# A change to a kernel

A Trainium2 kernel in raw Bass. Each change is traced through the code before it is run; then its result is given, and at the end why.

## The inputs

From the reference program:

~~~python
kernel_name = 'mk_audio_tower_d2_tok_audfeat256_r4_a3af2e'
~~~

The reference program's inputs, by name, type and shape:

~~~text
x: float32 [16, 750, 128]
L0_tok_filt: float32 [8, 128]
L0_tok_W_k: float32 [1024, 64]
L0_tok_b_k: float32 [64]
L0_attn_Wi: float32 [256, 64]
L0_attn_bi: float32 [256]
L0_attn_Wo: float32 [64, 256]
L0_attn_bo: float32 [64]
L0_attn_params_log: float32 [3, 128]
L0_ffn_Wq_pk: float32 [64, 512]
L0_ffn_pk_keys: float32 [2, 64, 8, 32]
L0_ffn_Wq: float32 [64, 512]
L0_ffn_keys_table: float32 [32768, 64]
L0_ffn_values_table: float32 [32768, 64]
L0_ffn_Wo: float32 [512, 64]
L1_attn_rotations: float32 [1, 64, 4, 4]
L1_attn_norm1_g: float32 [64]
L1_attn_norm1_b: float32 [64]
L1_attn_q_w: float32 [64, 64]
L1_attn_kv_w: float32 [64, 128]
L1_attn_norm2_g: float32 [64]
L1_attn_norm2_b: float32 [64]
L1_attn_fc1_w: float32 [64, 256]
L1_attn_fc1_b: float32 [256]
L1_attn_fc2_w: float32 [256, 64]
L1_attn_fc2_b: float32 [64]
L1_ffn_gate_w: float32 [64, 16]
L1_ffn_gate_b: float32 [16]
L1_ffn_w1: float32 [16, 64, 128]
L1_ffn_b1: float32 [16, 128]
L1_ffn_w2: float32 [16, 128, 64]
L1_ffn_b2: float32 [16, 64]
L1_ffn_gamma: float32 [64]
L1_ffn_beta: float32 [64]
~~~

## The kernel

This version passes the check below. Parts that the changes do not touch are left out, as marked.

~~~python
import math
from contextlib import ExitStack
import numpy as np
import concourse.bass as bass
from concourse import mybir
ALU = mybir.AluOpType
ACT = mybir.ActivationFunctionType
AX = mybir.AxisListType
F32 = mybir.dt.float32
I32 = mybir.dt.int32
U32 = mybir.dt.uint32
P = 128
D_IN = 128
C = 64
TAPS = 8
NST = 128
HEADS = 8
NKEY = 64
TOPK = 16
HASHES, BUCKETS = 4, 8
M_LSH = HASHES * BUCKETS
DH_LSH = C // HEADS
DFF = 4 * C
EXPERTS, FEXP = 16, 128
# ... lines 25 to 29 left out
CAND_LEN = [TOPK // (a + 1) for a in range(TOPK)]
CAND_OFF = [sum(CAND_LEN[:a]) for a in range(TOPK)]
NCAND = sum(CAND_LEN)
CAND_RUNS = []
for _a, _n in enumerate(CAND_LEN):
    if CAND_RUNS and CAND_RUNS[-1][2] == _n:
# ... lines 36 to 41 stand in the diff
        self.sem, self.per, self.b, self.n = sem, per, 0, 0
    def begin(self, b):
        self.b, self.n = b, 0
    def up(self):
        self.n += 1
        return 1
    def now(self):
        return self.b * self.per + self.n
    def end(self):
        assert self.n == self.per, (self.n, self.per)
def audio_tower(nc, x, filt, w_k, b_k, wi_t, bi, wo_t, bo, lru_log, wqpk_t, keys_t, wq, kv_rows, wo_pk,
                rot, n1g, n1b, q_w, kv_w, n2g, n2b, fc1_w, fc1_b, fc2_w, fc2_b,
                gate_w, gate_b, w1, b1, w2, b2, gamma, beta, out, h1_dram, n1t_dram):
    B, L, _ = x.shape
    N = L - TAPS
    NT = -(-N // P)
    NP_ = NT * P
# ... lines 59 to 64 stand in the diff
            return ctx.enter_context(nc.sbuf_tensor(name, shape, dt))
        ps = ctx.enter_context(nc.psum_tensor("ps", [P, 8 * 512], F32))
        def bank(i, n, rows=P, off=0):
            return ps[0:rows, i * 512 + off:i * 512 + off + n]
        ident = sb("ident", [P, P])
        causal = sb("causal", [P, P])
        ones_row = sb("ones_row", [1, P])
# ... lines 72 to 96 left out
        fc2_s = sb("fc2_s", [P, 2, C])
        fc2b_row = sb("fc2b_row", [1, C])
        gate_aug = sb("gate_aug", [C + 1, EXPERTS])
        w1_aug = sb("w1_aug", [C + 1, EXPERTS, FEXP])
        w2_s = sb("w2_s", [P, EXPERTS, C])
        b2_row = sb("b2_row", [1, EXPERTS, C])
        iota_c = sb("iota_c", [P, NCAND])
        iota_e = sb("iota_e", [P, EXPERTS])
        rank8 = sb("rank8", [P, BUCKETS])
        head_base = sb("head_base", [P, HEADS])
        valid = sb("valid", [P, NT])
        xrow = sb("xrow", [P, NT, D_IN])
        xt = sb("xt", [P, NP_ + TAPS])
# ... lines 110 to 118 left out
        tif = sb("tif", [P, 2 * HEADS, TOPK])
        cs = sb("cs", [P, HEADS, NCAND])
        ci = sb("ci", [P, HEADS, NCAND])
# ... lines 122 to 125 left out
        fpf = sb("fpf", [P, HEADS, TOPK])
        fsum = sb("fsum", [P, 2, HEADS])
        row_i = sb("row_i", [P, NT, HEADS * TOPK], U32)
        row_w = sb("row_w", [P, NT, HEADS * TOPK])
# ... lines 130 to 133 left out
        ring = sb("ring", [P, RING, TOPK, 2 * C])
        kv = sb("kv", [P, NT, 2, HEADS, C])
# ... lines 136 to 151 left out
        ln2 = sb("ln2", [P, 4, NT])
# ... lines 153 to 166 left out
        hexp = probt
        gl = sb("gl", [P, NT, EXPERTS])
        gtop = sb("gtop", [P, NT, 8])
        gidx = sb("gidx", [P, NT, 8], U32)
        gidf = sb("gidf", [P, NT, 8])
        gw = sb("gw", [P, 4, NT])
        coef = sb("coef", [P, NT, EXPERTS])
        coef2 = sb("coef2", [P, NT, EXPERTS])
        moe = on[:, 0:NT * C].rearrange("p (t c) -> p t c", c=C)
        sq2 = ot[:, :, :].rearrange("p g n -> p (g n)")[:, 0:NT * C].rearrange("p (t c) -> p t c", c=C)
        outb = sb("outb", [P, NT, C])
        rises = {}
        def sem(name, rise=None):
            rises[name] = rise
            return ctx.enter_context(nc.semaphore(name))
# ... lines 182 to 198 left out
        sims_used = sem("sims_used", NT)
# ... lines 200 to 206 stand in the diff
        c_loaded = sem("c_loaded", 32)
# ... lines 208 to 246 left out
        gsoft_out = sem("gsoft_out", 1)
        e_hid = sem("e_hid", EXPERTS)
        e_relu = sem("e_relu", EXPERTS)
        e_out = sem("e_out", EXPERTS)
        e_used = sem("e_used", EXPERTS)
        out_ready = sem("out_ready", 1)
        out_stored = sem("out_stored", 32)
# ... lines 254 to 260 stand in the diff
        set_vec, set_act, set_pe, set_pool = sem("set_vec"), sem("set_act"), sem("set_pe"), sem("set_pool")
        gate_pe, gate_pool, gate_vec = sem("gate_pe"), sem("gate_pool"), sem("gate_vec")
        def at(s, b, n):
            return b * rises[s.name] + n
        def after(s, b):
            return at(s, b, rises[s.name])
        def apart(e, count, b):
            if not isinstance(b, int):
                e.sem_inc(count, 1)
        block = ctx.enter_context(nc.Block())
        def is_first(b):
# ... lines 272 to 293 stand in the diff
                    turn_of(i)
            if B > 1:
                turn_of(B - 1, ahead=False)
            turn_of(B, ahead=False, gather=False)
        weights = [
# ... lines 299 to 306 left out
            (n1gb[:, 0, :], n1g.to_broadcast([P, C])), (n1gb[:, 1, :], n1b.to_broadcast([P, C])),
            (n2gb[:, 0, :], n2g.to_broadcast([P, C])), (n2gb[:, 1, :], n2b.to_broadcast([P, C])),
            (ngb[:, 0, :], gamma.to_broadcast([P, C])), (ngb[:, 1, :], beta.to_broadcast([P, C])),
            (rot_s[:, :], rot), (qw_s[:, :], q_w), (kvw_s[:, :], kv_w), (fc1_s[:, :], fc1_w),
            (fc1b_c[:, :], fc1_b),
            (fc2_s[:, :, :], fc2_w.rearrange("(g p) c -> p g c", p=P)), (fc2b_row[:, :], fc2_b),
            (gate_aug[0:C, :], gate_w), (gate_aug[C:C + 1, :], gate_b),
            (w1_aug[0:C, :, :], w1.rearrange("e h f -> h e f")), (w1_aug[C:C + 1, :, :], b1),
            (w2_s[:, :, :], w2.rearrange("e f h -> f e h")), (b2_row[:, :, :], b2),
        ]
        ALL_W = 16 * len(weights)
        @block.sync
        def _(sp):
# ... lines 320 to 373 left out
        def _(pool):
            g = nc.gpsimd
            n = [0]
            def one(ins):
                ins.then_inc(set_pool, 1)
                n[0] += 1
            one(g.memset(ident[:, :], 1.0))
            one(g.memset(causal[:, :], 0.0))
            one(g.memset(head_mask[:, :], 1.0))
            one(g.memset(v_mask[:, :, :], 1.0))
# ... lines 384 to 390 stand in the diff
            one(g.iota(rank8[:, :], pattern=[[-1, BUCKETS]], base=BUCKETS, channel_multiplier=0,
                       allow_small_or_imprecise_dtypes=True))
            one(g.iota(head_base[:, :], pattern=[[NKEY * NKEY, HEADS]], base=0, channel_multiplier=0,
                       allow_small_or_imprecise_dtypes=True))
            pool.wait_ge(set_pool, n[0])
            one(g.affine_select(out=ident[:, :], in_=ident[:, :], compare_op=ALU.is_equal, fill=0.0, base=0,
                                pattern=[[-1, P]], channel_multiplier=1))
            one(g.affine_select(out=causal[:, :], in_=causal[:, :], compare_op=ALU.is_ge, fill=NEG, base=0,
                                pattern=[[-1, P]], channel_multiplier=1))
            one(g.affine_select(out=head_mask[:, :], in_=head_mask[:, :], compare_op=ALU.is_ge, fill=0.0, base=0,
                                pattern=[[-DH_LSH, HEADS]], channel_multiplier=1))
            one(g.affine_select(out=v_mask[:, :, :].rearrange("p g (h d) -> p g h d", d=DH_LSH),
                                in_=v_mask[:, :, :].rearrange("p g (h d) -> p g h d", d=DH_LSH),
                                compare_op=ALU.is_ge, fill=0.0, base=0,
                                pattern=[[P, 2], [-M_LSH, HEADS], [0, DH_LSH]], channel_multiplier=1))
            one(g.affine_select(out=valid[:, :], in_=valid[:, :], compare_op=ALU.is_ge, fill=0.0, base=N - 1,
                                pattern=[[-P, NT]], channel_multiplier=-1))
            pool.wait_ge(set_pool, n[0])
            one(g.affine_select(out=head_mask[:, :], in_=head_mask[:, :], compare_op=ALU.is_ge, fill=0.0,
                                base=DH_LSH - 1, pattern=[[DH_LSH, HEADS]], channel_multiplier=-1))
            one(g.affine_select(out=v_mask[:, :, :].rearrange("p g (h d) -> p g h d", d=DH_LSH),
                                in_=v_mask[:, :, :].rearrange("p g (h d) -> p g h d", d=DH_LSH),
                                compare_op=ALU.is_ge, fill=0.0, base=M_LSH - 1,
                                pattern=[[-P, 2], [M_LSH, HEADS], [0, DH_LSH]], channel_multiplier=-1))
# ... lines 415 to 417 left out
            def body(b):
                for t in range(NT):
                    rows = P if t < NT - 1 else TAIL
                    pool.wait_ge(rows_ready, at(rows_ready, b, t + 1))
# ... lines 422 to 428 stand in the diff
                            g.indirect_dma_start(ring[0:rows, slot, r, :], None, kv_rows,
                                                 bass.IndirectOffsetOnAxis(ap=row_i[0:rows, t, j:j + 1], axis=0)
                                                 ).then_inc(gathered[slot], 16)
# ... lines 432 to 436 left out
        def _(act):
            a = nc.scalar
            act.wait_ge(set_vec, SET_ANGLE)
            a.activation(sin_t[:, :], sin_t[:, :], ACT.Sin, scale=6.2831845).then_inc(set_act, 1)
            a.activation(cos_t[:, :], cos_t[:, :], ACT.Sin, scale=6.2831845).then_inc(set_act, 1)
            act.wait_ge(set_pe, 2)
            a.activation(w_sim[:, :], bank(0, 1024, C), ACT.Copy).then_inc(set_act, 1)
            def copy_turned(turned, copied, dst, rows, b, base=0):
                act.wait_ge(turned, at(turned, b, base + 1))
                a.activation(dst[0:rows, 0:512], bank(0, 512, rows), ACT.Copy).then_inc(copied, 1)
                act.wait_ge(turned, at(turned, b, base + 2))
                a.activation(dst[0:rows, 512:NP_], bank(1, NP_ - 512, rows), ACT.Copy).then_inc(copied, 1)
            def take_root(i, buf, b, n):
                act.wait_ge(std[i], at(std[i], b, n))
                a.activation(buf[:, 2, :], buf[:, 1, :], ACT.Sqrt).then_inc(root[i], 1)
            def stage_a(b):
                copy_turned(x_turned, xt_ready, xt, P, b)
                act.wait_ge(conv_done, after(conv_done, b))
                a.activation(h0[:, :, :].rearrange("p t c -> p (t c)"), bank(2, NT * C), ACT.Relu
                             ).then_inc(h0_ready, 1)
                take_root(0, lnv, b, 1)
                copy_turned(z_turned, zt_ready, zt, C, b)
                take_root(1, lnv, b, 1)
                if not is_first(b):
                    act.wait_ge(a_stored, after(a_stored, b - 1))
                copy_turned(n1_turned, n1t_ready, n1t, C, b)
# ... lines 463 to 468 stand in the diff
                    a.activation(kt[:, :, t * P:(t + 1) * P],
                                 bank(t % 2, 512).rearrange("p (g n) -> p g n", g=HEADS // 2),
                                 ACT.Copy).then_inc(kt_ready, 1)
                a.activation(v[:, :, :, :].rearrange("p t h c -> p t (h c)"),
                             kv[:, :, 1, :, :].rearrange("p t h c -> p t (h c)"),
                             ACT.Copy).then_inc(v_ready, 1)
            def attention(b, i):
                n = (i + 1) * P
                act.wait_ge(q_done, at(q_done, b, i + 1))
                a.activation(qt[:, :, :].rearrange("p g n -> p (g n)"), bank(0, 512), ACT.Copy,
                             scale=C ** -0.5).then_inc(qt_ready, 1)
# ... lines 480 to 497 left out
            def lsh_a(b):
# ... lines 499 to 502 left out
                a.activation(rpt[:, :], bank(5, M_LSH, C + 1), ACT.Copy).then_inc(rpt_ready, 1)
# ... lines 504 to 506 left out
                a.activation(lqt[0:C, :].rearrange("c (g n) -> c g n", g=2),
                             ps[0:C, 1024:2048].rearrange("c (g n) -> c g n", g=2)[:, :, 0:HALF],
                             ACT.Copy, scale=DH_LSH ** -0.5).then_inc(lqt_ready, 1)
            def lsh_b(b):
                for t in range(NT):
# ... lines 512 to 514 left out
                    a.activation(probt[:, 0, 0:2 * P], bank(0, 2 * P), ACT.Copy).then_inc(lpt_ready, 1)
            def mlp(b):
                take_root(2, ln2, b, 3)
                copy_turned(lt_turned, lt_ready, lt, C, b, 2)
                for f in range(2):
                    act.wait_ge(fc1_done, at(fc1_done, b, f + 1))
                    a.activation(hidden[:, f, :].rearrange("p (g n) -> p g n", g=2),
                                 ps[:, 1024 * (1 + f):1024 * (2 + f)].rearrange("p (g n) -> p g n", g=2)[:, :, 0:HALF],
                                 ACT.Gelu, bias=fc1b_c[:, f:f + 1]).then_inc(hid_ready, 1)
            def moe_a(b):
                take_root(2, ln2, b, 4)
                copy_turned(lt_turned, lt_ready, lt, C, b, 4)
                act.wait_ge(gsoft_in, after(gsoft_in, b))
                a.activation(gw[:, 1, :], gw[:, 0, :], ACT.Exp).then_inc(gsoft_out, 1)
            def moe_b(b):
                for e in range(EXPERTS):
                    act.wait_ge(e_hid, at(e_hid, b, e + 1))
                    if e >= 2:
                        act.wait_ge(e_out, at(e_out, b, e - 1))
                    k = 2 + 2 * (e % 2)
                    a.activation(hexp[:, e % 2, :].rearrange("p (g n) -> p g n", g=2),
                                 ps[:, 512 * k:512 * (k + 2)].rearrange("p (g n) -> p g n", g=2)[:, :, 0:HALF],
                                 ACT.Relu).then_inc(e_relu, 1)
                take_root(2, ln2, b, 5)
            def rest(b, t):
                if t == 0:
                    attention(b, 0)
                    attention(b, 1)
                    attention(b, 2)
                elif t == 1:
                    attention(b, 3)
                    attention(b, 4)
                elif t == 2:
                    attention(b, 5)
# ... lines 549 to 560 stand in the diff
            pe.wait_ge(set_pool, SET_POOL)
            pe.wait_ge(w_loaded, ALL_W)
            pe.wait_ge(set_vec, SET_VEC - 1)
            wqb = ring[0:32, 0, 0:8, :].rearrange("p a b -> p (a b)")
# ... lines 565 to 577 left out
            def stage_a(b):
                pe.wait_ge(x_loaded, after(x_loaded, b))
                apart(pe, gate_pe, b)
                turn(lambda t: xrow[:, t, :], P, x_turned)
                pe.wait_ge(xt_ready, after(xt_ready, b))
                apart(pe, gate_pe, b)
                for t in range(NT):
                    o = bank(2, C, P, t * C)
                    for f in range(TAPS):
                        mm(o, xt[:, t * P + f:t * P + f + P], wc[:, f, :], start=(f == 0), stop=False)
                    last = mm(o, ones_row[:, :], bk_row[:, :], start=False, stop=True)
                last.then_inc(conv_done, 1)
                pe.wait_ge(z_ready, after(z_ready, b))
                apart(pe, gate_pe, b)
                turn(lambda t: z[:, t, :], C, z_turned)
                pe.wait_ge(zt_ready, after(zt_ready, b))
                apart(pe, gate_pe, b)
                for r in range(2):
                    for c in range(2):
                        last = mm(bank(2 + 2 * r + c, HALF), wi_aug[:, r * NST:(r + 1) * NST],
                                  zt[:, c * HALF:(c + 1) * HALF], start=True, stop=True)
                last.then_inc(u_done, 1)
                pe.wait_ge(y_ready, after(y_ready, b))
                apart(pe, gate_pe, b)
                for t in range(NT):
                    o = bank(2, C, P, t * C)
                    for r in range(2):
                        mm(o, wide[:, r, t * P:(t + 1) * P], wo_g[:, r, :], start=(r == 0), stop=False)
                    last = mm(o, ones_row[:, :], bo_row[:, :], start=False, stop=True)
                last.then_inc(lru_done, 1)
                pe.wait_ge(n1_ready, after(n1_ready, b))
                apart(pe, gate_pe, b)
                turn(lambda t: z[:, t, :], C, n1_turned)
                pe.wait_ge(n1t_ready, after(n1t_ready, b))
                apart(pe, gate_pe, b)
            def topk(b, t):
                for p in range(2):
                    last = mm(bank(4 + p, 512), n1t[:, t * P:(t + 1) * P], w_sim[:, p * 512:(p + 1) * 512],
                              start=True, stop=True)
                last.then_inc(sims_done, 1)
                pe.wait_ge(sims_used, at(sims_used, b, t + 1))
# ... lines 619 to 625 stand in the diff
                        apart(pe, gate_pe, b)
                    for g in range(HEADS // 2):
                        last = nc.tensor.transpose(bank(t % 2, P, P, g * P), kv[:, t, 0, 2 * g:2 * g + 2, :].rearrange("p h c -> p (h c)"),
                                                   ident[:, :])
                    last.then_inc(k_turned, 1)
                pe.wait_ge(kt_ready, after(kt_ready, b))
                apart(pe, gate_pe, b)
            def attention(b, i):
                n = (i + 1) * P
                if i == 0:
# ... lines 636 to 641 left out
                    pe.wait_ge(v_ready, after(v_ready, b))
# ... lines 643 to 760 left out
            def mlp(b):
                pe.wait_ge(y2_ready, after(y2_ready, b))
                apart(pe, gate_pe, b)
                turn(lambda t: tmp[:, t, :], C, lt_turned)
                pe.wait_ge(lt_ready, at(lt_ready, b, 4))
                apart(pe, gate_pe, b)
                for f in range(2):
                    for c in range(2):
                        last = mm(bank(2 + 2 * f + c, HALF), fc1_s[:, f * P:(f + 1) * P],
                                  lt[0:C, c * HALF:(c + 1) * HALF], start=True, stop=True)
                    last.then_inc(fc1_done, 1)
                pe.wait_ge(hid_ready, after(hid_ready, b))
                apart(pe, gate_pe, b)
                for t in range(NT):
                    for f in range(2):
                        mm(bank(6, C, P, t * C), hidden[:, f, t * P:(t + 1) * P], fc2_s[:, f, :],
                           start=(f == 0), stop=False)
                    last = mm(bank(6, C, P, t * C), ones_row[:, :], fc2b_row[:, :], start=False, stop=True)
                last.then_inc(fc2_done, 1)
# ... lines 780 to 789 left out
            def moe_b(b):
# ... lines 791 to 799 left out
                for e in range(EXPERTS):
# ... lines 801 to 807 left out
                    if e >= 2:
                        pe.wait_ge(e_used, at(e_used, b, e - 1))
                        apart(pe, gate_pe, b)
                    for t in range(NT):
                        o = bank(6 + e % 2, C, P, t * C)
                        mm(o, hexp[:, e % 2, t * P:(t + 1) * P], w2_s[:, e, :], start=True, stop=False)
                        last = mm(o, ones_row[:, :], b2_row[:, e, :], start=False, stop=True)
                    last.then_inc(e_out, 1)
            def rest(b, t):
                if t == 0:
                    attention(b, 0)
                    attention(b, 1)
                    attention(b, 2)
                elif t == 1:
                    attention(b, 3)
                    attention(b, 4)
                elif t == 2:
                    attention(b, 5)
# ... lines 826 to 835 stand in the diff
        def _(dve):
            vv = nc.vector
            TT, TS, STT = vv.tensor_tensor, vv.tensor_scalar, vv.scalar_tensor_tensor
# ... lines 839 to 912 left out
            first(vv.memset(ring[:, 0, :, :], 0.0))
            dve.wait_ge(set_act, 2)
            for s in ring_free:
# ... lines 916 to 922 stand in the diff
                dve.wait_ge(st.sem, st.now())
                TS(buf[:, 0, :], buf[:, 0, :], -1.0 / C, None, ALU.mult).then_inc(st.sem, st.up())
                dve.wait_ge(st.sem, st.now())
                TT(xo, x_in, buf[:, 0, :].unsqueeze(2).to_broadcast([P, NT, C]), ALU.add).then_inc(st.sem, st.up())
# ... lines 927 to 929 left out
                vv.tensor_reduce(buf[:, 1, :], sq, AX.X, ALU.add).then_inc(st.sem, st.up())
                dve.wait_ge(st.sem, st.now())
                TS(buf[:, 1, :], buf[:, 1, :], 1.0 / C, EPS, ALU.mult, ALU.add).then_inc(std[i], 1)
# ... lines 933 to 936 left out
            def stage_a(b):
# ... lines 938 to 949 left out
                TT(halves(w[4]), ui, cos_h, ALU.mult).then_inc(vec_a, va.up())
                TT(halves(w[5]), ur, sin_h, ALU.mult).then_inc(vec_a, va.up())
                dve.wait_ge(vec_a, va.now())
                TT(w[2], w[2], w[3], ALU.add).then_inc(vec_a, va.up())
                TT(w[4], w[4], w[5], ALU.subtract).then_inc(vec_a, va.up())
                dve.wait_ge(vec_a, va.now())
                decay = lam[:, 3:4].to_broadcast([P, NP_])
                vv.tensor_tensor_scan(w[3], decay, w[2], 0.0, ALU.mult, ALU.add).then_inc(vec_a, va.up())
                vv.tensor_tensor_scan(w[5], decay, w[4], 0.0, ALU.mult, ALU.add).then_inc(vec_a, va.up())
                dve.wait_ge(vec_a, va.now())
                TT(w[0], w[3], cos_t[:, :], ALU.mult).then_inc(vec_a, va.up())
                TT(w[2], w[5], sin_t[:, :], ALU.mult).then_inc(vec_a, va.up())
                TT(w[1], w[3], sin_t[:, :], ALU.mult).then_inc(vec_a, va.up())
                TT(w[4], w[5], cos_t[:, :], ALU.mult).then_inc(vec_a, va.up())
                dve.wait_ge(vec_a, va.now())
                TT(w[0], w[0], w[2], ALU.subtract).then_inc(vec_a, va.up())
# ... lines 966 to 971 left out
                dve.wait_ge(h1_ready, after(h1_ready, b))
                norm(va, h1a[:, :, :], z[:, :, :], sq, lnv, 1, 1, b).then_inc(n1_ready, 1)
                va.end()
            def topk(b, t):
                if t == 0:
                    vt.begin(b)
                dve.wait_ge(sims_done, at(sims_done, b, t + 1))
                apart(dve, gate_vec, b)
                sims = [bank(4, NKEY, P, g * NKEY) for g in range(2 * HEADS)]
                for g in range(2 * HEADS):
                    vv.max(tv[:, g, 0:8], sims[g]).then_inc(vec_t, vt.up())
                dve.wait_ge(vec_t, vt.now())
                apart(dve, gate_vec, b)
                for g in range(2 * HEADS):
                    vv.max_index(ti[:, g, 0:8], tv[:, g, 0:8], sims[g]).then_inc(vec_t, vt.up())
                for g in range(2 * HEADS):
                    ins = vv.match_replace(trest[:, g, :], tv[:, g, 0:8], sims[g], LOWEST)
                    if g < 2 * HEADS - 1:
                        ins.then_inc(vec_t, vt.up())
# ... lines 991 to 993 left out
                for g in range(2 * HEADS):
                    vv.max(tv[:, g, 8:16], trest[:, g, :]).then_inc(vec_t, vt.up())
                dve.wait_ge(vec_t, vt.now())
                apart(dve, gate_vec, b)
                for g in range(2 * HEADS):
                    vv.max_index(ti[:, g, 8:16], tv[:, g, 8:16], trest[:, g, :]).then_inc(vec_t, vt.up())
# ... lines 1000 to 1008 stand in the diff
                        off = CAND_OFF[a0]
                        TT(dst[:, :, off:off + na * ln].rearrange("p h (a l) -> p h a l", l=ln),
                                   src[:, 0:HEADS, a0:a0 + na].unsqueeze(3).to_broadcast([P, HEADS, na, ln]),
                                   src[:, HEADS:2 * HEADS, 0:ln].unsqueeze(2).to_broadcast([P, HEADS, na, ln]),
                                   ALU.add).then_inc(vec_t, vt.up())
                dve.wait_ge(vec_t, vt.now())
                apart(dve, gate_vec, b)
                for h in range(HEADS):
                    vv.max(fs[:, h, 0:8], cs[:, h, :]).then_inc(vec_t, vt.up())
                dve.wait_ge(vec_t, vt.now())
                apart(dve, gate_vec, b)
                for h in range(HEADS):
                    vv.max_index(fp[:, h, 0:8], fs[:, h, 0:8], cs[:, h, :]).then_inc(vec_t, vt.up())
                for h in range(HEADS):
                    vv.match_replace(cs2[:, h, :], fs[:, h, 0:8], cs[:, h, :], LOWEST).then_inc(vec_t, vt.up())
                dve.wait_ge(vec_t, vt.now())
                apart(dve, gate_vec, b)
                for h in range(HEADS):
                    vv.max(fs[:, h, 8:16], cs2[:, h, :]).then_inc(vec_t, vt.up())
                dve.wait_ge(vec_t, vt.now())
                apart(dve, gate_vec, b)
                for h in range(HEADS):
                    vv.max_index(fp[:, h, 8:16], fs[:, h, 8:16], cs2[:, h, :]).then_inc(vec_t, vt.up())
                TT(fe[:, :, :], fs[:, :, :], fs[:, :, 0:1].to_broadcast([P, HEADS, TOPK]),
                   ALU.subtract).then_inc(soft_in, 1)
# ... lines 1034 to 1051 stand in the diff
                vv.reciprocal(fsum[:, 1, :], fsum[:, 0, :]).then_inc(vec_t, vt.up())
                dve.wait_ge(vec_t, vt.now())
                TT(row_w[:, t, :].rearrange("p (h r) -> p h r", r=TOPK), fe[:, :, :],
                           fsum[:, 1, :].unsqueeze(2).to_broadcast([P, HEADS, TOPK]), ALU.mult).then_inc(vec_t, vt.up())
                vv.tensor_copy(row_i[:, t, :], fpf[:, :, :].rearrange("p h r -> p (h r)")
                               ).then_inc(rows_ready, 1)
# ... lines 1058 to 1085 stand in the diff
                    vc.begin(b)
                for h in range(HEADS):
# ... lines 1088 to 1097 left out
                TT(on[:, :].rearrange("p (h c) -> p h c", c=C), bank(6, 512).rearrange("p (h c) -> p h c", c=C),
                   rinv[:, :].unsqueeze(2).to_broadcast([P, HEADS, C]), ALU.mult).then_inc(on_ready, 1)
            tiles = lambda x: x.rearrange("p (t c) -> p t c", c=C)
            def lsh_a(b):
                dve.wait_ge(ffn_done, after(ffn_done, b))
                vv.memset(lqt[C:C + 1, :], 1.0).then_inc(vec_c, vc.up())
                TT(h1c[:, :, :], h1c[:, :, :], tiles(bank(7, NT * C)), ALU.add).then_inc(vec_c, vc.up())
                dve.wait_ge(vec_c, vc.now())
                norm(vc, h1c[:, :, :], n2[:, :, :], sq2[:, :, :], ln2, 2, 1, b).then_inc(vec_c, vc.up())
                dve.wait_ge(vec_c, vc.now())
                norm(vc, n2[:, :, :], xh[:, :, 0:C], sq2[:, :, :], ln2, 2, 2, b).then_inc(vec_c, vc.up())
# ... lines 1109 to 1171 left out
            def mlp(b):
                dve.wait_ge(vec_c, vc.now())
                TT(n2[:, :, :], n2[:, :, :], tmp[:, :, :], ALU.add).then_inc(vec_c, vc.up())
                dve.wait_ge(vec_c, vc.now())
                norm(vc, n2[:, :, :], tmp[:, :, :], sq2[:, :, :], ln2, 2, 3, b).then_inc(vec_c, vc.up())
                dve.wait_ge(vec_c, vc.now())
                TT(tmp[:, :, :], tmp[:, :, :], n2gb[:, 0:1, :].to_broadcast([P, NT, C]), ALU.mult).then_inc(vec_c, vc.up())
                dve.wait_ge(vec_c, vc.now())
                TT(tmp[:, :, :], tmp[:, :, :], n2gb[:, 1:2, :].to_broadcast([P, NT, C]), ALU.add
                   ).then_inc(y2_ready, 1)
                TT(h1c[:, :, :], h1c[:, :, :], n2[:, :, :], ALU.add).then_inc(vec_c, vc.up())
                dve.wait_ge(vec_c, vc.now())
                dve.wait_ge(fc2_done, after(fc2_done, b))
                TT(h1c[:, :, :], h1c[:, :, :], tiles(bank(6, NT * C)), ALU.add).then_inc(vec_c, vc.up())
                dve.wait_ge(vec_c, vc.now())
                norm(vc, h1c[:, :, :], n2[:, :, :], sq2[:, :, :], ln2, 2, 4, b).then_inc(n3_ready, 1)
            def moe_a(b):
                dve.wait_ge(gate_done, after(gate_done, b))
                vv.tensor_copy(gl[:, :, :], bank(7, NT * EXPERTS).rearrange("p (t e) -> p t e", t=NT)).then_inc(vec_c, vc.up())
# ... lines 1191 to 1198 left out
                TT(gw[:, 0, :], gtop[:, :, 1], gtop[:, :, 0], ALU.subtract).then_inc(gsoft_in, 1)
# ... lines 1200 to 1202 left out
                TS(gw[:, 3, :], gw[:, 1, :], 1.0, None, ALU.add).then_inc(vec_c, vc.up())
# ... lines 1204 to 1208 left out
                ie = iota_e[:, :].unsqueeze(1).to_broadcast(te)
                TT(coef[:, :, :], gidf[:, :, 0:1].to_broadcast(te), ie, ALU.is_equal).then_inc(vec_c, vc.up())
                TT(coef2[:, :, :], gidf[:, :, 1:2].to_broadcast(te), ie, ALU.is_equal).then_inc(vec_c, vc.up())
                dve.wait_ge(vec_c, vc.now())
                TT(coef[:, :, :], coef[:, :, :], gw[:, 2, :].unsqueeze(2).to_broadcast(te), ALU.mult).then_inc(vec_c, vc.up())
                TT(coef2[:, :, :], coef2[:, :, :], gw[:, 3, :].unsqueeze(2).to_broadcast(te), ALU.mult).then_inc(vec_c, vc.up())
                dve.wait_ge(vec_c, vc.now())
                TT(coef[:, :, :], coef[:, :, :], coef2[:, :, :], ALU.add).then_inc(vec_c, vc.up())
                dve.wait_ge(vec_c, vc.now())
            def moe_b(b):
                for e in range(EXPERTS):
                    dve.wait_ge(e_out, at(e_out, b, e + 1))
                    dst = moe if e == 0 else tmp
                    dve.wait_ge(vec_c, vc.now())
                    TT(dst[:, :, :], tiles(bank(6 + e % 2, NT * C)), coef[:, :, e:e + 1].to_broadcast([P, NT, C]),
                       ALU.mult).then_inc(e_used, 1)
                    dve.wait_ge(e_used, at(e_used, b, e + 1))
                    if e > 0:
                        TT(moe[:, :, :], moe[:, :, :], tmp[:, :, :], ALU.add).then_inc(vec_c, vc.up())
                dve.wait_ge(vec_c, vc.now())
                TT(moe[:, :, :], moe[:, :, :], n2[:, :, :], ALU.add).then_inc(vec_c, vc.up())
                dve.wait_ge(vec_c, vc.now())
                norm(vc, moe[:, :, :], tmp[:, :, :], sq2[:, :, :], ln2, 2, 5, b).then_inc(vec_c, vc.up())
                dve.wait_ge(vec_c, vc.now())
                TT(tmp[:, :, :], tmp[:, :, :], ngb[:, 0:1, :].to_broadcast([P, NT, C]), ALU.mult).then_inc(vec_c, vc.up())
                dve.wait_ge(vec_c, vc.now())
                TT(tmp[:, :, :], tmp[:, :, :], ngb[:, 1:2, :].to_broadcast([P, NT, C]), ALU.add).then_inc(vec_c, vc.up())
# ... lines 1236 to 1240 left out
                dve.sem_inc(c_used, 1)
                vc.end()
            def rest(b, t):
# ... lines 1244 to 1250 left out
                elif t == 2:
                    attention(b, 5)
# ... lines 1253 to 1265 stand in the diff
SET_VEC = 72
def kernel(x, L0_tok_filt, L0_tok_W_k, L0_tok_b_k, L0_attn_Wi, L0_attn_bi, L0_attn_Wo, L0_attn_bo,
# ... lines 1268 to 1273 left out
    row = lambda a: np.asarray(a).reshape(1, -1)
    arrays = dict(
# ... lines 1276 to 1281 left out
        kv_rows=np.concatenate([np.asarray(L0_ffn_keys_table), np.asarray(L0_ffn_values_table)], axis=1),
        wo_pk=np.asarray(L0_ffn_Wo), rot=np.asarray(L1_attn_rotations).reshape(C, -1),
        n1g=row(L1_attn_norm1_g), n1b=row(L1_attn_norm1_b), q_w=np.asarray(L1_attn_q_w),
        kv_w=np.asarray(L1_attn_kv_w), n2g=row(L1_attn_norm2_g), n2b=row(L1_attn_norm2_b),
        fc1_w=np.asarray(L1_attn_fc1_w), fc1_b=np.asarray(L1_attn_fc1_b).reshape(2, P).T, fc2_w=np.asarray(L1_attn_fc2_w),
        fc2_b=row(L1_attn_fc2_b), gate_w=np.asarray(L1_ffn_gate_w), gate_b=row(L1_ffn_gate_b),
        w1=np.asarray(L1_ffn_w1), b1=np.asarray(L1_ffn_b1)[None], w2=np.asarray(L1_ffn_w2),
        b2=np.asarray(L1_ffn_b2)[None], gamma=row(L1_ffn_gamma), beta=row(L1_ffn_beta),
    )
    arrays = {name: np.ascontiguousarray(a) for name, a in arrays.items()}
    nc = bacc.Bacc("TRN2", target_bir_lowering=False, num_devices=1)
    args = {name: nc.dram_tensor(f"in_{name}", a.shape, mybir.dt.from_np(a.dtype), kind="ExternalInput").ap()
# ... lines 1294 to 1302 left out
~~~

## The check

Each version is built for the chip and then run in the instruction-level simulator with its race detector on. The run must end, and the outputs must be finite and agree with the reference within bounds. A version can fail by a data race, a semaphore race, a deadlock, NaN or inf, wrong values, a read of memory that it has not written, or a refusal by the build. The simulator fills memory that was never written with NaN and refuses most reads of bytes that still belong to an earlier tile. The race detector takes semaphore waits and drains, with what follows from them, as order. Queue order serves between TensorE's matmuls and transposes, except in the row-tile case below; on another engine it does not order a compute instruction's write after an earlier compute instruction's read, whatever the distance. It also counts as data races, when nothing orders them, two engines on one PSUM bank and 32-partition quadrant, reads included; two matmuls from different row tiles of one tiling mode into one bank and quadrant; and two Pool instructions in which different Q7 cores both read or both write the same 16 partitions, the cores being counted from each operand's start partition. A wait on an engine's compute instruction covers its earlier compute instructions. Most reads of SBUF or PSUM bytes last written under another tensor's name are refused, padding included.

## Change 1, to the kernel above

~~~diff
--- before.py
+++ after.py
@@ -36,6 +36,7 @@
         CAND_RUNS[-1][1] += 1
     else:
         CAND_RUNS.append([_a, 1, _n])
+SPREAD = 16384.0
 RING = 4
 class Steps:
     def __init__(self, sem, per):
@@ -59,6 +60,7 @@
     TAIL = N - (NT - 1) * P
     XTAIL = L - (NT - 1) * P
     HALF = NP_ // 2
+    USES = NT * HEADS // RING
     assert HALF <= 512 and NCAND == 50
     with ExitStack() as ctx:
         def sb(name, shape, dt=F32):
@@ -200,7 +202,7 @@
         soft_in = sem("soft_in", NT)
         soft_exp = sem("soft_exp", NT)
         rows_ready = sem("rows_ready", NT)
-        kv_ready = sem("kv_ready", NT)
+        weighed = sem("weighed", NT * HEADS)
         k_turned = sem("k_turned", NT)
         kt_ready = sem("kt_ready", NT)
         v_ready = sem("v_ready", 1)
@@ -254,7 +256,7 @@
         std = [sem("std0", 1), sem("std1", 1), sem("std2", 5)]
         root = [sem("root0", 1), sem("root1", 1), sem("root2", 5)]
         vec_a, vec_t = sem("vec_a", STEPS["vec_a"]), sem("vec_t", STEPS["vec_t"])
-        vec_g, vec_c = sem("vec_g", STEPS["vec_g"]), sem("vec_c", STEPS["vec_c"])
+        vec_c = sem("vec_c", STEPS["vec_c"])
         gathered = [sem(f"gathered{i}") for i in range(RING)]
         ring_free = [sem(f"ring_free{i}") for i in range(RING)]
         w_loaded = sem("w_loaded")
@@ -272,22 +274,22 @@
             return isinstance(b, int) and b == 0
         def pipeline(e, stage_a, topk, weigh, kv_final, rest):
             def turn_of(i, ahead=True, gather=True, behind=True):
-                if ahead:
-                    stage_a(i + 1)
                 for t in range(NT):
                     if gather:
                         weigh(i, t, 0)
+                        if t < NT - 1:
+                            topk(i, t + 1)
+                        elif ahead:
+                            topk(i + 1, 0)
+                        weigh(i, t, 1)
+                    if ahead and t == NT - 2:
+                        stage_a(i + 1)
                     if behind:
                         rest(i - 1, t)
-                    if gather:
-                        weigh(i, t, 1)
-                    if ahead:
-                        topk(i + 1, t)
                 if gather:
                     kv_final(i)
             stage_a(0)
-            for t in range(NT):
-                topk(0, t)
+            topk(0, 0)
             turn_of(0, ahead=B > 1, behind=False)
             if B > 2:
                 with e.Fori(1, B - 1) as i:
@@ -384,7 +386,7 @@
             one(g.memset(valid[:, :], 1.0))
             one(g.iota(cos_t[:, :], pattern=[[1, NP_]], base=0, channel_multiplier=0,
                        allow_small_or_imprecise_dtypes=True))
-            one(g.iota(iota_c[:, :], pattern=[[1, NCAND]], base=0, channel_multiplier=0,
+            one(g.iota(iota_c[:, :], pattern=[[int(SPREAD), NCAND]], base=0, channel_multiplier=0,
                        allow_small_or_imprecise_dtypes=True))
             one(g.iota(iota_e[:, :], pattern=[[1, EXPERTS]], base=0, channel_multiplier=0,
                        allow_small_or_imprecise_dtypes=True))
@@ -422,7 +424,7 @@
                     pool.sem_inc(gate_pool, 1)
                     for h in range(HEADS):
                         use, slot = divmod(t * HEADS + h, RING)
-                        pool.wait_ge(ring_free[slot], b * (NT * HEADS // RING) + use + 1)
+                        pool.wait_ge(ring_free[slot], b * USES + use + 1)
                         pool.sem_inc(gate_pool, 1)
                         for r in range(TOPK):
                             j = h * TOPK + r
@@ -463,6 +465,15 @@
             def topk(b, t):
                 act.wait_ge(soft_in, at(soft_in, b, t + 1))
                 a.activation(fe[:, :, :], fe[:, :, :], ACT.Exp).then_inc(soft_exp, 1)
+            def weigh(b, t, half):
+                act.wait_ge(rows_ready, at(rows_ready, b, t + 1))
+                for h in range(half * HEADS // 2, (half + 1) * HEADS // 2):
+                    use, slot = divmod(t * HEADS + h, RING)
+                    act.wait_ge(gathered[slot], (b * USES + use + 1) * 16 * TOPK)
+                    for k in range(TOPK):
+                        last = a.activation(ring[:, slot, k, :], ring[:, slot, k, :], ACT.Copy,
+                                            scale=row_w[:, t, h * TOPK + k:h * TOPK + k + 1])
+                    last.then_inc(weighed, 1)
             def kv_final(b):
                 for t in range(NT):
                     act.wait_ge(k_turned, at(k_turned, b, t + 1))
@@ -549,12 +560,11 @@
                     lsh_a(b)
                 elif t == 3:
                     lsh_b(b)
-                elif t == 4:
                     mlp(b)
+                elif t == 5:
                     moe_a(b)
-                else:
                     moe_b(b)
-            pipeline(act, stage_a, topk, lambda i, t, half: None, kv_final, rest)
+            pipeline(act, stage_a, topk, weigh, kv_final, rest)
         @block.tensor
         def _(pe):
             mm = nc.tensor.matmul
@@ -619,7 +629,8 @@
                 apart(pe, gate_pe, b)
             def kv_final(b):
                 for t in range(NT):
-                    pe.wait_ge(kv_ready, at(kv_ready, b, t + 1))
+                    for s in ring_free:
+                        pe.wait_ge(s, b * USES + (t + 1) * HEADS // RING + 1)
                     apart(pe, gate_pe, b)
                     if t >= 2:
                         pe.wait_ge(kt_ready, at(kt_ready, b, t - 1))
@@ -826,10 +837,9 @@
                     lsh_a(b)
                 elif t == 3:
                     lsh_b(b)
-                elif t == 4:
                     mlp(b)
+                elif t == 5:
                     moe_a(b)
-                else:
                     moe_b(b)
             pipeline(pe, stage_a, topk, lambda i, t, half: None, kv_final, rest)
         @block.vector
@@ -916,7 +926,6 @@
                 dve.sem_inc(s, 1)
             va = Steps(vec_a, STEPS["vec_a"])
             vt = Steps(vec_t, STEPS["vec_t"])
-            vg = Steps(vec_g, STEPS["vec_g"])
             vc = Steps(vec_c, STEPS["vec_c"])
             def norm(st, x_in, xo, sq, buf, i, n, b):
                 vv.tensor_reduce(buf[:, 0, :], x_in, AX.X, ALU.add).then_inc(st.sem, st.up())
@@ -1000,9 +1009,8 @@
                 dve.wait_ge(vec_t, vt.now())
                 vv.tensor_copy(tif[:, :, :], ti[:, :, :]).then_inc(vec_t, vt.up())
                 dve.wait_ge(vec_t, vt.now())
-                STT(out=tif[:, HEADS:2 * HEADS, :], in0=tif[:, HEADS:2 * HEADS, :], scalar=float(NKEY),
-                            in1=head_base[:, :].unsqueeze(2).to_broadcast([P, HEADS, TOPK]),
-                            op0=ALU.mult, op1=ALU.add).then_inc(vec_t, vt.up())
+                TS(tif[:, HEADS:2 * HEADS, :], tif[:, HEADS:2 * HEADS, :], float(NKEY), None,
+                   ALU.mult).then_inc(vec_t, vt.up())
                 dve.wait_ge(vec_t, vt.now())
                 for dst, src in ((cs, tv), (ci, tif)):
                     for a0, na, ln in CAND_RUNS:
@@ -1034,18 +1042,24 @@
                 dve.wait_ge(soft_in, at(soft_in, b, t + 1))
                 vv.tensor_copy(fpf[:, :, :], fp[:, :, :]).then_inc(vec_t, vt.up())
                 dve.wait_ge(vec_t, vt.now())
+                TS(fpf[:, :, :], fpf[:, :, :], SPREAD, None, ALU.mult).then_inc(vec_t, vt.up())
+                TT(ci[:, :, :], ci[:, :, :], iota_c[:, :].unsqueeze(1).to_broadcast([P, HEADS, NCAND]),
+                   ALU.add).then_inc(vec_t, vt.up())
+                dve.wait_ge(vec_t, vt.now())
                 HH = HEADS // 2
                 for k in range(2):
                     oh = onehot.rearrange("p (h r c) -> p h r c", h=HH, c=NCAND)
                     hs = slice(k * HH, (k + 1) * HH)
                     TT(oh, fpf[:, hs, :].unsqueeze(3).to_broadcast([P, HH, TOPK, NCAND]),
-                               iota_c[:, :].unsqueeze(1).unsqueeze(1).to_broadcast([P, HH, TOPK, NCAND]),
-                               ALU.is_equal).then_inc(vec_t, vt.up())
+                       ci[:, hs, :].unsqueeze(2).to_broadcast([P, HH, TOPK, NCAND]),
+                       ALU.subtract).then_inc(vec_t, vt.up())
                     dve.wait_ge(vec_t, vt.now())
-                    TT(oh, oh, ci[:, hs, :].unsqueeze(2).to_broadcast([P, HH, TOPK, NCAND]), ALU.mult).then_inc(vec_t, vt.up())
+                    vv.tensor_reduce(fpf[:, hs, :], oh, AX.X, ALU.min, apply_absolute_value=True
+                                     ).then_inc(vec_t, vt.up())
                     dve.wait_ge(vec_t, vt.now())
-                    vv.tensor_reduce(fpf[:, hs, :], oh, AX.X, ALU.add).then_inc(vec_t, vt.up())
-                    dve.wait_ge(vec_t, vt.now())
+                TT(fpf[:, :, :], fpf[:, :, :], head_base[:, :].unsqueeze(2).to_broadcast([P, HEADS, TOPK]),
+                   ALU.add).then_inc(vec_t, vt.up())
+                dve.wait_ge(vec_t, vt.now())
                 dve.wait_ge(soft_exp, at(soft_exp, b, t + 1))
                 vv.tensor_reduce(fsum[:, 0, :], fe[:, :, :], AX.X, ALU.add).then_inc(vec_t, vt.up())
                 dve.wait_ge(vec_t, vt.now())
@@ -1058,28 +1072,14 @@
                 if t == NT - 1:
                     vt.end()
             def weigh(b, t, half):
-                if t == 0 and half == 0:
-                    vg.begin(b)
-                    if not is_first(b):
-                        dve.wait_ge(k_turned, after(k_turned, b - 1))
-                        dve.wait_ge(v_ready, after(v_ready, b - 1))
-                dve.wait_ge(rows_ready, at(rows_ready, b, t + 1))
+                if t == 0 and half == 0 and not is_first(b):
+                    dve.wait_ge(k_turned, after(k_turned, b - 1))
+                    dve.wait_ge(v_ready, after(v_ready, b - 1))
                 for h in range(half * HEADS // 2, (half + 1) * HEADS // 2):
-                    use, slot = divmod(t * HEADS + h, RING)
-                    dve.wait_ge(gathered[slot], (b * (NT * HEADS // RING) + use + 1) * 16 * TOPK)
-                    TT(ring[:, slot, :, :], ring[:, slot, :, :],
-                               row_w[:, t, h * TOPK:(h + 1) * TOPK].unsqueeze(2).to_broadcast([P, TOPK, 2 * C]),
-                               ALU.mult).then_inc(vec_g, vg.up())
-                    dve.wait_ge(vec_g, vg.now())
-                    vv.tensor_reduce(kv[:, t, :, h, :],
-                                             ring[:, slot, :, :].rearrange("p r (k c) -> p k c r", k=2),
-                                             AX.X, ALU.add).then_inc(vec_g, vg.up())
-                    dve.wait_ge(vec_g, vg.now())
-                    dve.sem_inc(ring_free[slot], 1)
-                if half == 1:
-                    dve.sem_inc(kv_ready, 1)
-                if t == NT - 1 and half == 1:
-                    vg.end()
+                    slot = (t * HEADS + h) % RING
+                    dve.wait_ge(weighed, at(weighed, b, t * HEADS + h + 1))
+                    vv.tensor_reduce(kv[:, t, :, h, :], ring[:, slot, :, :].rearrange("p r (k c) -> p k c r", k=2),
+                                     AX.X, ALU.add).then_inc(ring_free[slot], 1)
             def attention(b, i):
                 n = (i + 1) * P
                 if i == 0:
@@ -1253,13 +1253,12 @@
                     lsh_a(b)
                 elif t == 3:
                     lsh_b(b)
-                elif t == 4:
                     mlp(b)
+                elif t == 5:
                     moe_a(b)
-                else:
                     moe_b(b)
             pipeline(dve, stage_a, topk, weigh, lambda b: None, rest)
-STEPS = dict(vec_a=25, vec_t=870, vec_g=96, vec_c=123)
+STEPS = dict(vec_a=25, vec_t=876, vec_c=123)
 SET_POOL = 17
 SET_ZEROED = 1
 SET_ANGLE = 69
~~~

### Trace

1. The hunks in order:
 - SPREAD = 16384 and USES are new. `kv_ready` becomes `weighed` (NT*HEADS per item), and `vec_g` goes.
 - `pipeline` is reordered: topk(i, t+1) and topk(i+1, 0) now stand between the weigh halves, stage_a(i+1) moves to t == NT-2, and only topk(0, 0) precedes the turns.
 - `iota_c` steps by 16384. The Pool wait uses USES.
 - ACT gains `weigh`, scaling `ring` in place. The PE `kv_final` waits on the four `ring_free`.
 - `rest` moves mlp to t == 3 and moe_a to t == 5.
 - In DVE topk the STT becomes TS, and a spread-and-min lookup replaces the one-hot. DVE weigh keeps only the reduce. vec_t goes from 870 to 876.

2. Sizes. `rest` names attention 0 to 5 and t up to 5, so NT = 6, NP_ = 768, HALF = 384 and USES = 48/4 = 12. The old vec_g of 96 is 2*48, which agrees.

3. Does 876 match? The old count is 145 per tile. Two operations are added (TS on fpf, TT on ci). Each k loses one of three increments, so minus two. The head_base add is one more. That gives 146, and 6*146 = 876. The assert in `vt.end()` holds.

4. Is the new lookup exact? ci is at most 63*64+63 = 4095, and the largest spread value is 49*16384+4095 = 806911, below 2^24. At the matching candidate the difference is -idx, with absolute value at most 4095. Any other candidate differs by at least 16384-4095 = 12289. The min of absolutes is therefore idx. head_base (4096*h) is added afterwards. Writing `fpf[:, hs, :]` by the reduce follows the wait on the subtract that read it. Values hold.

5. Ring handshake. For t=0, h=0: slot 0, use 0. Pool waits for `ring_free[0]` >= 1, met by the setup `dve.sem_inc(s, 1)`. Sixteen gathers add 256, and ACT waits for (0+0+1)*256. Sixteen Copies follow and the last increments `weighed`, covering the earlier ones. DVE waits for 1, reduces, and increments `ring_free[0]` to 2. For h=4, use 1, Pool waits for 2. At t=5, h=7: slot 3, use 11, leaving 13. PE's wait for t=5 is 6*8//4+1 = 13. These agree, with the completion increment attached to the reduce itself.

6. Are the ACT operands legal? Input and output are SBUF fp32, and scale is a `[P,1]` slice of `row_w`. The Trainium skill's ScalarE page allows a per-partition pointer scale. `row_w` is written by a DVE TT before the `rows_ready` increment, and ACT waits on `rows_ready`; a wait on an engine's compute instruction covers its earlier compute instructions.

7. Can topk overwrite `row_w` while ACT reads it? topk(i+1, 0) writes `row_w[:, 0, :]` after DVE has waited for `weighed` in tile 5, half 0. All tile 0 Copies are done by then. No conflict.

8. Does the new order close a cycle? DVE weigh(0,0,0) needs ACT weigh, which needs gathers, which need `rows_ready` 1 from topk(0,0), emitted first. topk(0,1) on each engine follows. The same holds at t=3. At t=4, topk(i,5) precedes stage_a(i+1), so n1t of item i is consumed before it is replaced; topk(i+1,0) at t=5 follows stage_a. Queue orders agree across engines.

9. PSUM in the moved parts. mlp uses banks 0 to 6, and PE waits for `hid_ready` before stage_a writes banks 2 to 5. moe's turn writes banks 0 and 1 after `n1t_ready`. topk's banks 4 and 5 are released by `sims_used`. Aliases of `onehot` and `wide` are left out.

10. Step counters across turns. Formerly all of topk(i+1, 0..5) lay in one turn. Now item i's topk starts in turn i-1 and ends in turn i. What does `vt.b` hold?
 `if t == 0: vt.begin(b)` is the only setter, and `now()` returns `self.b * self.per + self.n`.
 In turn_of(0), topk(1, 0) calls begin(1), so vt.b = 1, the integer, and n = 146.
 Then `with e.Fori(1, B - 1) as i:` has its body emitted once. Its first topk is topk(i, 1), with t=1, so no begin. Every `vec_t` wait in topk(i, 1..5) is emitted with the constant 1*876 + n, not i*876 + n.

11. Run it. Trip i=1: waits are 876+146+..., correct. Then topk(i+1, 0) calls begin(i+1), whose waits are 2*876+n.
 Trip i=2 (present when B >= 4): vec_t stands at 2*876+146 = 1898 on entering topk(2, 1). The first wait there, after 16 `vv.max`, is 876+146+16 = 1038. It passes at once.
 `max_index(ti..., tv...)` then reads the `tv` that `vv.max` writes, with nothing waited on. The same happens between `tensor_copy(fpf)` and the TS on fpf. The VectorE page says same-engine order and the DRAIN do not make a read after write safe. That is a data race.

12. After the loop, turn_of(B-1) emits topk(B-1, 1..5) with vt.b = i+1, built on the loop variable outside its loop. If it still reads B-2, the value is right; if it has advanced, waits ask for B*876+n and never pass. What the builder does there is not shown.

13. Are other counters split? `vc.begin` is in attention 0 and `vc.end` in moe_b, in one turn; `va` stays within stage_a. `at(...)` uses the passed b. Only vt is split.

14. How many items? B comes from x. With B <= 2 all indices are integers and vt.b is right throughout. The `apart` and `isinstance(b, int)` code exists only for a looping b, which points to B > 2. With B = 3 step 11 does not bite.

15. Forecast: the strongest finding is vt carrying base 1 into every loop trip, so from trip 2 the topk waits pass too early and DVE reads its own unfinished writes. That comes before the post-loop waits in step 12, which could hang or be refused. The ring, lookup and counts close. A data race is expected first, unless B is too small.

Verdict before the run: it fails with a data race (chance of passing: 13 in 100).

### Result

The version deadlocked.

~~~text
DeadlockException: Deadlock detected!
simulate(): machine quiescent with 7 timeline(s) still parked — deadlock:
  Core 0: DVE waits for ACT, ACT waits for DVE.
  The program has branches, so an instruction said to be still to come may never run.
  Core 0: DVE is stuck at I-16634 (Reciprocal, kernel.py:943): root2 (Sem177) is 3 and must be >= 4. ACT I-6871 (Activation, kernel.py:453) adds 1 on each pass of its loop, and ACT is stuck in that loop at I-7159; 14 more instructions would add to it.
  Core 0: ACT is stuck at I-7159 (Activation, kernel.py:467): soft_in (Sem118) is 11 and must be >= 12. DVE I-15394 (TensorTensor, kernel.py:1040) adds 1 on each pass of its loop, and DVE is stuck in that loop at I-16634; 10 more instructions would add to it.
  Core 0: PL is stuck at I-4463 (EventSemaphore, just before kernel.py:431): ring_free0 (Sem185) is 21 and must be >= 22. DVE I-15222 (TensorReduce, kernel.py:1081) adds 1 on each pass of its loop, and DVE is stuck in that loop at I-16634; 23 more instructions would add to it.
  Core 0: PE is stuck at I-10757 (EventSemaphore, just before kernel.py:585): sims_used (Sem117) is 11 and must be >= 12. DVE I-15290 (MatchReplace, kernel.py:997) adds 1 on each pass of its loop, and DVE is stuck in that loop at I-16634; 10 more instructions would add to it.
  Core 0: SP is stuck at I-19506 (FusedRegOps, just before kernel.py:336): h1_ready (Sem111) is 2 and must be >= 3. DVE I-16919 (TensorTensor, kernel.py:979) would add 1, but comes 212 instructions after I-16634, where DVE is stuck.
~~~

## Trying a fix

DVE's `mlp` ends in the `norm` that waits for the fourth `root2` of the item. ACT supplies it first thing in `moe_a`. The change put `mlp` at t == 3 and `moe_a` at t == 5, so in loop trip 1 DVE holds at `root2` 3 of 4 for item 0, while ACT must first pass topk(1, 5), whose `soft_in` is 11 of 12 and comes later on DVE. Pool, PE and SP wait behind DVE. The fourth root must stand in ACT's `mlp`; this keeps the new schedule and leaves `n3_ready` where it is. The loop is entered, so B is at least 3 and the split `vt` of steps 10 and 12 would show next: each topk call must set the counter's item.

~~~diff
--- before.py
+++ after.py
@@ -533,6 +533,6 @@
                                  ps[:, 1024 * (1 + f):1024 * (2 + f)].rearrange("p (g n) -> p g n", g=2)[:, :, 0:HALF],
                                  ACT.Gelu, bias=fc1b_c[:, f:f + 1]).then_inc(hid_ready, 1)
+                take_root(2, ln2, b, 4)
             def moe_a(b):
-                take_root(2, ln2, b, 4)
                 copy_turned(lt_turned, lt_ready, lt, C, b, 4)
                 act.wait_ge(gsoft_in, after(gsoft_in, b))
@@ -985,4 +985,6 @@
                 if t == 0:
                     vt.begin(b)
+                else:
+                    vt.b = b
                 dve.wait_ge(sims_done, at(sims_done, b, t + 1))
                 apart(dve, gate_vec, b)
~~~

ACT now gives root 4 after both Gelus; its `std` wait needs only `fc2_done`, which PE posts in the same `mlp`, so no cycle remains there. Setting `vt.b` leaves `n` alone, so 876 still closes and every wait names its own item, after the loop too. The remaining risk is a left-out alias between the scratch of `stage_a` and what lives from `mlp` to `moe_a`, or a left-out SP order. Passing is somewhat likelier than not. Chance of passing: 66 in 100.

The patched version passed the check.

The run confirms that no wait cycle is left; the patched version was not run on a chip. It cures the hang and gives up no part of the change. Moving DVE's fourth `norm` to the head of its `moe_a` would also pair the two. That `vt` "would show next" stays unproven: no run had only the first hunk. The aliases feared were a guess at left-out lines.

## Why change 1 failed

The deciding rule: two in-order streams hang when each is held at a wait whose increment stands behind the other's wait. In the original kernel `mlp` and `moe_a` both stood under `t == 4` with nothing between, which protected the pair.

The second fault's rule: a wait for at least a count does not cover increments beyond that count, so on a later trip a stale count leaves that trip's writes unordered. An integer base set while the program is built does not follow the loop. Before the change every trip's topk calls began with t == 0, which set it.

A chip would hang too; the Trainium skill's hang page names unsatisfiable waits as a usual cause.

The trace in hindsight. Step 8 went wrong. It ended "Queue orders agree across engines" after following only weigh, topk and stage_a, and never placed `rest` in the order. Step 9 visited mlp for banks only.

The printed `norm(..., 2, 4, b)` in DVE's `mlp` against `take_root(2, ln2, b, 4)` at the head of ACT's `moe_a` shows the split. The norm's wait on the root stands in lines left out, but the message reports it: DVE is stuck with `root2` at 3 where it must be at least 4, and ACT, whose activation in `take_root` adds to it, is stuck at `soft_in`.

Steps 10 and 11 found a second fault in the code: `vt` keeps integer base 1 for topk(i, 1..5) in the loop body. The hang came in the first trip, where that base is right, so no run showed it. The patched version does not have it: every topk call sets `vt.b`, by `begin` at t == 0 and by `vt.b = b` otherwise. Step 15 ranked this race first, though it needs a second trip.

To carry over. When a change re-slots phases in a shared schedule for several engines, pair each wait in a phase with the phase that holds its increment on the other engine, and check that no newly interposed phase on that engine waits for the blocked one.
